# A change to a kernel

A Trainium2 kernel in raw Bass. Each change is traced through the code before it is run; then its result is given, and at the end why.

## The inputs

The reference program's inputs, by name, type and shape:

~~~text
L0_attn_x: float32 [2, 2048, 512]
L0_attn_q_w: float32 [512, 512]
L0_attn_k_w: float32 [32, 512]
L0_attn_v_w: float32 [32, 512]
L0_attn_o_w: float32 [512, 512]
L0_ffn_router_logits: float32 [512, 8]
L0_ffn_gating_einsum: float32 [8, 2, 512, 512]
L0_ffn_linear: float32 [8, 512, 512]
L0_ffn_per_expert_scale: float32 [8]
L0_ffn_router_scale: float32 [512]
L1_attn_W_in: float32 [512, 1536]
L1_attn_b_in: float32 [1536]
L1_attn_W_out: float32 [512, 512]
L1_attn_b_out: float32 [512]
L1_attn_gamma: float32 [512]
L1_attn_beta: float32 [512]
L1_ffn_gate_w: float32 [1408, 512]
L1_ffn_up_w: float32 [1408, 512]
L1_ffn_down_w: float32 [512, 1408]
L1_ffn_gate_s: float32 [1408]
L1_ffn_up_s: float32 [1408]
L1_ffn_down_s: float32 [512]
~~~

## The kernel

This version passes the check below. Parts that the changes do not touch are left out, as marked.

~~~python
from contextlib import ExitStack
import concourse.bass as bass
from concourse import mybir
F32 = mybir.dt.float32
F32R = mybir.dt.float32r
I32 = mybir.dt.int32
U32 = mybir.dt.uint32
ALU = mybir.AluOpType
ACT = mybir.ActivationFunctionType
AX = mybir.AxisListType
P = 128
B, S, D = 2, 2048, 512
T = B * S
NT = T // P
DC = D // P
E, H = 8, 512
# ... lines 17 to 20 left out
HEADS, HD = 16, 32
INTER = 1408
IC = INTER // P
# ... lines 24 to 28 left out
class Memory:
# ... lines 30 to 33 left out
    def sb(self, name, shape, dt=F32):
        return self.ctx.enter_context(self.nc.sbuf_tensor(f"{self.stage}_{name}", shape, dt))
    def ps(self, name, shape, dt=F32):
        return self.ctx.enter_context(self.nc.psum_tensor(f"{self.stage}_{name}_ps", shape, dt))
    def sem(self, name):
        handle = self.nc.alloc_semaphore(f"{self.stage}_{name}_sem")
        self.sems_held.append(handle)
# ... lines 41 to 45 left out
    def sems(self, name, n):
        return [self.sem(f"{name}{k}") for k in range(n)]
# ... lines 48 to 64 left out
def setup_stage(nc, const):
    with ExitStack() as ctx:
        mem = Memory(nc, ctx, "setup")
# ... lines 68 to 70 left out
        def _(pool):
            pool.memset(const["ident"][:], 0.0).then_inc(filled, 1)
            pool.memset(const["before"][:], 1.0).then_inc(filled, 1)
            pool.memset(const["ones"][:], 1.0).then_inc(filled, 1)
# ... lines 75 to 81 left out
def routing_stage(nc, stage, const, x, scale, logits_w, expert_scale, w_experts, box, yn, plan):
    with ExitStack() as ctx:
        mem = Memory(nc, ctx, stage)
# ... lines 85 to 106 left out
        both = lgT[:, (4 + 2 * TOPK) * W:(5 + 2 * TOPK) * W, :].rearrange("p w (e t) -> p (w e) t", t=NT)
# ... lines 108 to 131 left out
        x_in, y_st, raw_in = mem.sems("x_in", NX), mem.sems("y_st", NX), mem.sems("raw_in", WPIECES)
        whi_rdy, neg_rdy, wlo_in, next_in = mem.sem("whi_rdy"), mem.sem("neg_rdy"), mem.sems("wlo_in", 2), mem.sem("next_in")
# ... lines 134 to 141 left out
        def piece(buf, n):
            return buf[:, n * WPIECE:(n + 1) * WPIECE]
        @block.sync
        def _(sp):
# ... lines 146 to 159 left out
            for n in range(2 * WPIECES):
                arrived = raw_in[n] if n < WPIECES else next_in
                sp.dma_start(piece(box["lo"], n).bitcast(F32), w_experts[n // WPIECES, :, n % WPIECES, :]).then_inc(arrived, 16)
# ... lines 163 to 166 left out
        def _(pool):
# ... lines 168 to 193 left out
            for n in range(WPIECES):
                pool.wait_ge(neg_rdy, n + 1)
                pool.dma_start(piece(box["lo"], n).bitcast(F32), box["raw"][:, n % 2, :], accum_op=ALU.add).then_inc(wlo_in[n % 2], 16)
# ... lines 197 to 199 left out
        def _(act):
# ... lines 201 to 203 left out
            def step(t, k, i, last):
# ... lines 205 to 207 left out
                act.activation(yT[:, k % 2, :], tr[:, k % 2, :], ACT.Copy).then_inc(yT_rdy, 1)
                if not (isinstance(t, int) and t == 0):
                    keep(t - 1, (k - 1) % 2)
            def keep(t, k):
                act.wait_ge(lgT_rdy, t + 1)
                act.activation(lgT[0:E, bass.ds(t, 1), :], lgT_ps[k].unsqueeze(1), ACT.Copy).then_inc(lgT_kept, 1)
# ... lines 214 to 220 left out
            for n in range(WPIECES):
                act.wait_ge(raw_in[n], 16)
                act.activation(piece(box["hi"], n), piece(box["lo"], n).bitcast(F32), ACT.Copy).then_inc(whi_rdy, 1)
# ... lines 224 to 226 left out
                act.activation(box["raw"][:, n % 2, :], piece(box["hi"], n).bitcast(F32), ACT.Copy, scale=-1.0).then_inc(neg_rdy, 1)
        @block.tensor
        def _(pe):
# ... lines 230 to 262 left out
            for h, es in enumerate(halves):
                pe.matmul(count_ps[:, es], totals[:, h, :], inside[:], start=True, stop=True, skip_group_check=True)
                ins = pe.matmul(pre_ps[:, es, :], totals[:, h, :], within[:], start=False, stop=True, skip_group_check=True)
            ins.then_inc(ranked, 1)
            pe.wait_ge(tab_rdy, 4)
            for c in range(5):
                ins = pe.matmul(tab_ps[:, c, :], tabf[0:SLOT_TILES, c:c + 1], const["ident"][0:SLOT_TILES, 0:SLOT_TILES], start=True, stop=True, skip_group_check=True)
# ... lines 270 to 277 left out
        def _(dve):
# ... lines 279 to 298 left out
            def step(t, k, i, last):
                ahead = not (last and k == NX - 1)
# ... lines 301 to 305 left out
                dve.reciprocal(rstd[:, bass.ds(t, 1)], sd[:, bass.ds(t, 1)]).then_inc(rstd_rdy, 1)
# ... lines 307 to 320 left out
            then(dve.reciprocal(small["rr"][:], small["msd"][:]))
# ... lines 322 to 326 left out
            def best(values, top, at, onehot):
# ... lines 328 to 330 left out
                then(dve.tensor_reduce(at[:], wide["cand"][:], AX.X, ALU.min))
                then(dve.tensor_tensor(onehot[:], spread(at[:], E), spread(iota_e[:], NT, 1), ALU.is_equal))
# ... lines 333 to 355 left out
            dve.tensor_copy(plan["slot"][:].rearrange("p k t -> p (k t)"), slotf[:])
# ... lines 357 to 384 left out
            for row, column in enumerate((2, 3, 1, 4)):
# ... lines 386 to 388 left out
            then(dve.reciprocal(share[:, 0, :], small["den"][:]))
# ... lines 390 to 393 left out
def expert_stage(nc, stage, const, yn, ys, w_experts, box, plan):
    with ExitStack() as ctx:
        mem = Memory(nc, ctx, stage)
        w_hi, w_lo, raw = box["hi"], box["lo"], box["raw"]
        AHEAD = 4
# ... lines 399 to 409 left out
        at = mem.ps("at", [P, 2, H])
        dn = mem.ps("dn", [P, 2, D])
        raw_in, w_rdy, hi_w = mem.sems("raw_in", 2), mem.sem("w_rdy"), mem.sem("hi_w")
        rows_rdy, x_in, st, hi_next = mem.sem("rows_rdy"), mem.sems("x_in", AHEAD), mem.sems("st", 2), mem.sem("hi_next")
# ... lines 414 to 420 left out
        def _(pool):
# ... lines 422 to 431 left out
            def load(e, n):
                pool.dma_start(raw[:, n % 2, :], w_experts[bass.ds(e, 1), :, n, :].rearrange("a p m -> (a p) m")).then_inc(raw_in[n % 2], 16)
            def refill(j, e):
                with pool.If(e > 0):
                    off = pool.value_load(plan["next"][0:1, 2, bass.ds(j, 1)], min_val=0, max_val=WPIECES * WPIECE)
                    after = pool.value_load(plan["next"][0:1, 1, bass.ds(j, 1)], min_val=0, max_val=E - 1)
                    read = pool.value_load(plan["next"][0:1, 3, bass.ds(j, 1)], min_val=0, max_val=E - 3)
                    pool.wait_ge(dn_rdy, j + 3 - LAG)
                    for n in range(WPIECES):
                        pool.wait_ge(raw_in[n % 2], read * (16 * WPIECES // 2) + 16 * (n // 2 + 1))
                        part = bass.ds(off + n * WPIECE, WPIECE)
                        pool.tensor_tensor(w_hi[:, part], raw[:, n % 2, :], const["ones"][:, 0:1].to_broadcast([P, WPIECE]), ALU.mult).then_inc(hi_w, 1)
                        pool.wait_ge(hi_w, read * WPIECES + (n + 1))
                        pool.tensor_tensor(w_lo[:, part], raw[:, n % 2, :], w_hi[:, part].bitcast(F32), ALU.subtract).then_inc(w_rdy, 1)
# ... lines 446 to 448 left out
                        else:
                            load(after, n + 2 - WPIECES)
# ... lines 451 to 455 left out
            for n in range(WPIECES):
                part = slice((WPIECES + n) * WPIECE, (WPIECES + n + 1) * WPIECE)
                raw_part = w_lo[:, part].bitcast(F32)
                pool.tensor_tensor(w_hi[:, part], raw_part, const["ones"][:, 0:1].to_broadcast([P, WPIECE]), ALU.mult).then_inc(hi_next, 1)
# ... lines 460 to 471 left out
        def _(sp):
            sp.sem_inc(st[0], 16)
            sp.sem_inc(st[1], 16)
            def step(j, k, i, last):
# ... lines 476 to 481 left out
        def _(pe):
            warm(pe, const, tr[:, 0, 0:P], 10)
            used = pe.value_load(plan["used"][0:1, 0:1], min_val=FULL, max_val=NTL)
            def where_used(j, matmuls, done):
                if isinstance(j, int) and j >= FULL:
                    with pe.If(used > j):
                        matmuls()
                    with pe.Else():
                        pe.sem_inc(done, 1)
# ... lines 491 to 499 left out
            def up(j, k):
# ... lines 501 to 505 left out
                def matmuls():
                    for c in range(DC):
                        xh, xl = x_hi[:, k, c * P:(c + 1) * P], x_lo[:, k, c * P:(c + 1) * P]
                        for n, (a, w) in enumerate(((xh, w_hi), (xh, w_lo), (xl, w_hi))):
# ... lines 510 to 514 left out
            def turn_act(j, k):
                pe.wait_ge(ac_rdy, j + 2)
                pe.wait_ge(alo_rdy, j + 1)
                for c in range(DC):
                    ins = pe.transpose(at[:, k, c * P:(c + 1) * P], ac[:, k, c * P:(c + 1) * P], const["ident"][:])
                ins.then_inc(at_rdy, 1)
            def down(j, k):
                off = pe.value_load(plan["tile"][0:1, 1, bass.ds(j, 1)], min_val=0, max_val=WPIECES * WPIECE)
                pe.wait_ge(alo_rdy, j + 3)
                def matmuls():
                    for c in range(DC):
                        ah, al = a_hi[:, k, c * P:(c + 1) * P], a_lo[:, k, c * P:(c + 1) * P]
                        for n, (a, w) in enumerate(((ah, w_hi), (ah, w_lo), (al, w_hi))):
# ... lines 528 to 556 left out
        def _(act):
            def x_part(j, k):
                act.wait_ge(tr_rdy, j + 1)
                act.activation(x_hi[:, k, :], tr[:, k, :], ACT.Copy).then_inc(xhi_rdy, 1)
# ... lines 561 to 563 left out
            def a_part(j, k):
                act.wait_ge(at_rdy, j + 1)
                act.activation(a_hi[:, k, :], at[:, k, :], ACT.Copy).then_inc(ahi_rdy, 1)
            def out(j, k, i):
                act.wait_ge(dn_rdy, j + 3)
                act.wait_ge(st[k], 16 * (i + 1))
                act.activation(ob[:, k, :], dn[:, k, :], ACT.Copy).then_inc(ob_rdy, 1)
# ... lines 571 to 587 left out
        def _(dve):
# ... lines 589 to 594 left out
            def a_part(j, k):
                dve.wait_ge(ahi_rdy, j + 1)
                dve.tensor_tensor(a_lo[:, k, :], at[:, k, :], a_hi[:, k, :].bitcast(F32), ALU.subtract).then_inc(alo_rdy, 1)
# ... lines 598 to 610 left out
class Front:
    def __init__(self, mem, const, x, nx, ny, joined=None, x_new=None, ng=2):
        self.const, self.x, self.nx, self.ny, self.joined, self.x_to, self.ng = const, x, nx, ny, joined, x_new, ng
# ... lines 614 to 620 left out
        self.x_in = mem.sems("x_in", nx)
        (self.bn_rdy, self.mv_rdy, self.sd_rdy, self.rstd_rdy, self.y_rdy, self.tr_rdy, self.hi_rdy, self.lo_rdy) = (
            mem.sem(n) for n in ("bn_rdy", "mv_rdy", "sd_rdy", "rstd_rdy", "y_rdy", "tr_rdy", "hi_rdy", "lo_rdy"))
        if joined:
            self.gb = mem.sb("gb", [P, ng, TOPK, D])
            self.g_in = mem.sems("g_in", ng)
            self.x_st = mem.sems("x_st", nx)
# ... lines 628 to 643 left out
    def gather(self, pool, begin=0, end=NT):
        ys, plan = self.joined
        for t in range(begin, end):
            if t >= self.ng:
                pool.wait_ge(self.x_rdy, t - self.ng + 1)
            for k in range(TOPK):
                pool.indirect_dma_start(
                    self.gb[:, t % self.ng, k, :], None, ys, bass.IndirectOffsetOnAxis(ap=plan["slot"][:, k, t:t + 1], axis=0),
# ... lines 652 to 666 left out
    def first(self, dve):
# ... lines 668 to 670 left out
    def normalise(self, dve, t, k, i, ky, ahead):
# ... lines 672 to 678 left out
        dve.reciprocal(self.rstd[:, k % 2:k % 2 + 1], self.sd[:, k % 2:k % 2 + 1]).then_inc(self.rstd_rdy, 1)
# ... lines 680 to 695 left out
    def hi(self, act, t, k, to):
        act.wait_ge(self.tr_rdy, t + 1)
        act.activation(to, self.tr[:, k % 2, :].rearrange("p (c m) -> p c m", c=DC), ACT.Copy).then_inc(self.hi_rdy, 1)
    def lo(self, dve, t, k, to, hi):
        dve.wait_ge(self.hi_rdy, t + 1)
        dve.tensor_tensor(to, self.tr[:, k % 2, :].rearrange("p (c m) -> p c m", c=DC), hi.bitcast(F32), ALU.subtract).then_inc(self.lo_rdy, 1)
# ... lines 702 to 706 left out
def projection_stage(nc, stage, const, x, x_new, joined, q_w, k_w, v_w, q_parts, kst, v, spare):
    with ExitStack() as ctx:
        mem = Memory(nc, ctx, stage)
        ys, plan = joined
        NQ = HEADS * HD
        NG, QC = NT // GA, NQ // P
        NX, NGB, NY, NQB = 8, 6, 2, 4
        AHEAD = GA
# ... lines 715 to 723 left out
        wkv_hi, wkv_lo = mem.sb("wkv_hi", [P, DC, 4 * HD], F32R), mem.sb("wkv_lo", [P, DC, 4 * HD], F32R)
        q_hi, q_lo = mem.sb("q_hi", [P, NQB, QW], F32R), mem.sb("q_lo", [P, NQB, QW], F32R)
        vT = mem.sb("vT", [HD, QW])
# ... lines 727 to 729 left out
        v_ps = mem.ps("v", [P, GA, HD])
# ... lines 731 to 734 left out
        w_in, x_in, g_in, x_st, q_st = (mem.sems(n, k) for n, k in (("w_in", DC), ("x_in", NX), ("g_in", NGB), ("x_st", NX), ("q_st", NQB)))
# ... lines 736 to 739 left out
        def _(sp):
# ... lines 741 to 749 left out
            def query(s):
                g, m, k = s // QC, s % QC, s % NQB
                sp.wait_ge(sm["qlo_rdy"], s + 1)
                for n, part in enumerate((q_hi, q_lo)):
# ... lines 754 to 756 left out
            for n in range(3):
                sp.dma_start(raw_kv[:, :, n * HD:(n + 1) * HD], k_w).then_inc(sm["kv_in"], 16)
            sp.dma_start(raw_kv[:, :, 3 * HD:], v_w).then_inc(sm["kv_in"], 16)
# ... lines 760 to 781 left out
        def _(pool):
            def gather(t):
                if t >= NGB:
                    pool.wait_ge(sm["x_rdy"], t - NGB + 1)
                for k in range(TOPK):
                    pool.indirect_dma_start(
                        gb[:, t % NGB, k, :], None, ys, bass.IndirectOffsetOnAxis(ap=plan["slot"][:, k, t:t + 1], axis=0),
# ... lines 789 to 796 left out
        def _(pe):
# ... lines 798 to 804 left out
            def keys_values(g):
# ... lines 806 to 812 left out
                for c in range(DC):
                    for n, (a, b) in enumerate(products((wkv_hi[:, c, :], wkv_lo[:, c, :]), (y_hi[:, g2, c, :], y_lo[:, g2, c, :]))):
                        ins = pe.matmul(kv_ps[:], a, b, start=(c == 0 and n == 0), stop=(c == DC - 1 and n == 2))
                ins.then_inc(sm["kv_rdy"], 1)
            def query(s):
# ... lines 818 to 820 left out
                for c in range(DC):
# ... lines 822 to 824 left out
                    for n, (a, b) in enumerate(products(wq, (y_hi[:, g2, c, :], y_lo[:, g2, c, :]))):
                        ins = pe.matmul(q_ps[:, s % 2, :], a, b, start=(c == 0 and n == 0), stop=(c == DC - 1 and n == 2))
                ins.then_inc(sm["q_rdy"], 1)
            def values(g):
# ... lines 829 to 831 left out
                for j in range(GA):
                    ins = pe.transpose(v_ps[:, j, :], vT[:, j * P:(j + 1) * P], const["ident"][0:HD, 0:HD])
# ... lines 834 to 846 left out
        def _(act):
# ... lines 848 to 857 left out
            def high(t):
# ... lines 859 to 861 left out
                act.activation(tile_of(y_hi, t), tr[:, t % 2, :].rearrange("p (c m) -> p c m", c=DC), ACT.Copy).then_inc(sm["hi_rdy"], 1)
            def weights_kv():
                act.wait_ge(sm["kv_in"], 64)
                act.activation(wkv_hi[:], raw_kv, ACT.Copy).then_inc(sm["kvhi_rdy"], 1)
            def weights_q(c):
                act.wait_ge(w_in[c], 16)
                act.activation(wq_hi[:, c, :], raw_q[:, c, :], ACT.Copy).then_inc(sm["qwhi_rdy"], 1)
            def keys_values(g):
                act.wait_ge(sm["kv_rdy"], g + 1)
                act.activation(kst[0:3 * HD, g * QW:(g + 1) * QW], kv_ps[0:3 * HD, :], ACT.Copy).then_inc(sm["khi_rdy"], 1)
                if g:
                    act.wait_ge(sm["v_rdy"], g)
                act.activation(vT[:], kv_ps[3 * HD:, :], ACT.Copy).then_inc(sm["vT_rdy"], 1)
            def values(g):
                act.wait_ge(sm["v_rdy"], g + 1)
                act.activation(v[:, g * GA:(g + 1) * GA, :], v_ps[:], ACT.Copy).then_inc(sm["v_kept"], 1)
            def query(s):
# ... lines 879 to 882 left out
                act.activation(q_hi[:, k, :], q_ps[:, s % 2, :], ACT.Copy).then_inc(sm["qhi_rdy"], 1)
# ... lines 884 to 919 left out
        def _(dve):
# ... lines 921 to 932 left out
            def scales(t):
# ... lines 934 to 937 left out
                dve.reciprocal(rs[:, k:k + 1], sd[:, k:k + 1]).then_inc(sm["rs_rdy"], 1)
# ... lines 939 to 949 left out
            def keys(g):
                dve.wait_ge(sm["khi_rdy"], g + 1)
                kl = kst[HD:2 * HD, g * QW:(g + 1) * QW]
                dve.tensor_tensor(kl, kv_ps[HD:2 * HD, :], kl.bitcast(F32), ALU.subtract).then_inc(sm["klo_rdy"], 1)
# ... lines 954 to 983 left out
                if s + AHEAD + 3 < NT:
                    front(s + AHEAD + 3)
                if s + AHEAD + 2 < NT:
                    scales(s + AHEAD + 2)
                if s + AHEAD < NT:
                    low(s + AHEAD)
                if s % QC == 1:
                    keys(s // QC)
                if s:
                    query(s - 1)
            query(NT - 1)
QT = S // P
HALF = HEADS // 2
UNITS = 2 * QT
BATCH = 4
SBANKS, MBANKS = 3, 4
LEAD = 24
# ... lines 1001 to 1009 stand in the diff
def attention_stage(nc, stage, const, q_parts, kst, v, attn, o_w, w_hi, w_lo):
    with ExitStack() as ctx:
# ... lines 1012 to 1031 stand in the diff
                                 "p_rdy", "pv_rdy", "pair_rdy", "sum_rdy", "inv_rdy", "o_rdy",
                                 "vals_kept", "sums_kept"))
        block = ctx.enter_context(nc.Block())
        N = B * QT
        HALVES = 2 * N
        BATCHES = N * UNITS // BATCH
# ... lines 1038 to 1044 stand in the diff
            return half if at == 0 and i == 3 and 0 <= half < HALVES else None
        am_use = []
        for c in range(-LEAD // BATCH, BATCHES):
            for i in range(2 * BATCH):
                if 2 * (c * BATCH + LEAD) + i < PIECES_ALL:
                    am_use.append(("max", 2 * (c * BATCH + LEAD) + i))
# ... lines 1051 to 1066 stand in the diff
                n, h = divmod(x, 2)
                k = n % 2
                for r, part in enumerate((0, 0, 1)):
                    src = q_parts[part, h * HALF * HD:(h + 1) * HALF * HD, n * P:(n + 1) * P].rearrange("(h d) q -> d h q", d=HD)
                    sp.dma_start(qst[r * HD:(r + 1) * HD, k, h * HALF:(h + 1) * HALF, :].bitcast(F32), src).then_inc(q_in[k][h], 16)
            def maxima(x):
                n, h = divmod(x, 2)
                sp.wait_ge(mT_kept, x + 1)
                for part in range(2):
                    row = KROWS + part
                    sp.dma_start(qst[row:row + 1, n % 2, h * HALF:(h + 1) * HALF, :].bitcast(F32),
                                 mT[part * HALF:(part + 1) * HALF, :]).then_inc(m_in[h], 16)
            for x in range(4):
                load(x)
            for c in range(DC):
                sp.dma_start(raw[:, c, :], o_w[:, c, :]).then_inc(w_in, 16)
            maxima(0)
            for x in range(HALVES):
                if x + 1 < HALVES:
                    maxima(x + 1)
                if x + 4 < HALVES:
# ... lines 1088 to 1090 left out
        def _(pe):
# ... lines 1092 to 1098 left out
            def score(s):
                half, r = divmod(s, HPIECES)
                n, h = divmod(half, 2)
                kt, g = divmod(r, 2)
# ... lines 1103 to 1105 left out
                hh = h * HALF + g * 4
                o = (n // QT) * S + kt * P
                pe.matmul(sc[:, s % SBANKS, :], kst[0:KROWS + 2, o:o + P], qst[0:KROWS + 2, n % 2, hh:hh + 4, :],
                          start=True, stop=True).then_inc(s_rdy, 1)
            def maxi(a):
                half, r = divmod(a, HPIECES)
                n, h = divmod(half, 2)
                hd, block = divmod(r, KBLOCKS)
                if r == 0:
                    pe.wait_ge(q_in[n % 2][h], (n // 2) * 48 + 48)
                bank = am_bank(("max", a))
                o = (n // QT) * S + block * 4 * P
                pe.matmul(am[:, bank, :], qst[0:KROWS, n % 2, h * HALF + hd, :], kst[0:KROWS, o:o + 4 * P],
                          start=True, stop=True).then_inc(am_rdy, 1)
            def turn(half):
                pe.wait_ge(ms_rdy, half + 1)
                bank = am_bank(("turn", half))
                pe.transpose(am[0:2 * HALF, bank, 0:P], msplit[:].rearrange("p s h -> p (s h)").bitcast(F32),
                             const["ident"][:]).then_inc(mT_rdy, 1)
            def values(u):
                half, kt = divmod(u, QT)
                n = half // 2
                pe.wait_ge(p_rdy, SBANKS + 2 * u + 2)
                for j in range(4):
# ... lines 1130 to 1146 stand in the diff
                        score(s)
                for i in range(2 * BATCH):
                    a, s = 2 * (c * BATCH + LEAD) + i, 2 * c * BATCH + SBANKS + i
                    if a < PIECES_ALL:
                        maxi(a)
                    if turn_due(c, i) is not None:
                        turn(turn_due(c, i))
                    if c >= 0 and s < PIECES_ALL:
                        score(s)
# ... lines 1156 to 1172 stand in the diff
            act.sem_inc(pair_rdy, RING // 2)
            act.wait_ge(w_in, 16 * DC)
# ... lines 1175 to 1190 stand in the diff
                if g == 0:
                    act.wait_ge(pv_rdy, u + 1)
                    if u % 2 == 0:
                        act.wait_ge(pair_rdy, u // 2 + 1)
                act.activation(pt[:, u % RING, g * 4 * P:(g + 1) * 4 * P], sc[:, s % SBANKS, :], ACT.Exp, scale=HD ** -0.5).then_inc(p_rdy, 1)
                c, i = divmod(s + 1 - AHEAD, 2 * BATCH)
# ... lines 1197 to 1220 stand in the diff
            def maxi(a):
                half, r = divmod(a, HPIECES)
                hd, block = divmod(r, KBLOCKS)
                hh = (half % 2) * HALF + hd
                dve.wait_ge(am_rdy, a + 1)
                dve.tensor_reduce(mx[:, hh, block:block + 1], am[:, am_slot["max", a] % MBANKS, :], AX.X, ALU.max).then_inc(mx_rdy, 1)
            def split(half):
                h = half % 2
                dve.wait_ge(mx_rdy, HPIECES * (half + 1))
                dve.tensor_reduce(neg[:], mx[:, h * HALF:(h + 1) * HALF, :], AX.X, ALU.max, negate=True).then_inc(neg_rdy, 1)
                dve.wait_ge(mT_rdy, half + 1)
                dve.tensor_reduce(msplit[:, 0, :], mx[:, h * HALF:(h + 1) * HALF, :], AX.X, ALU.max, negate=True).then_inc(neg_rdy, 1)
                dve.wait_ge(neg_rdy, 2 * half + 2)
                dve.tensor_tensor(msplit[:, 1, :], neg[:], msplit[:, 0, :].bitcast(F32), ALU.subtract).then_inc(ms_rdy, 1)
            def keep(half):
                n, h = divmod(half, 2)
                dve.wait_ge(mT_rdy, half + 2)
                if half:
                    dve.wait_ge(m_in[1 - h], n * 32 + (32 if h else 0))
                dve.tensor_copy(mT[:], am[0:2 * HALF, am_slot["turn", half] % MBANKS, 0:P]).then_inc(mT_kept, 1)
            def shares(half, piece):
                if piece == 0:
                    dve.wait_ge(sums_kept, half + 1)
# ... lines 1244 to 1255 stand in the diff
                    if a < PIECES_ALL:
                        maxi(a)
                    if turn_due(c, i) is not None:
                        keep(turn_due(c, i))
# ... lines 1260 to 1272 stand in the diff
    with ExitStack() as ctx:
        mem = Memory(nc, ctx, stage)
        NX = 4
        a_hi = mem.sb("a_hi", [P, 2, D], F32R)
        a_lo = mem.sb("a_lo", [P, 2, D], F32R)
        xb = mem.sb("xb", [P, NX, D])
        ob = mem.sb("ob", [P, 2, D])
        pr = mem.ps("pr", [P, 2, D])
        x_in, st = mem.sems("x_in", NX), mem.sems("st", 2)
        hi_rdy, lo_rdy, pr_rdy, ob_rdy = (mem.sem(n) for n in ("hi_rdy", "lo_rdy", "pr_rdy", "ob_rdy"))
        block = ctx.enter_context(nc.Block())
        def rows(t):
            return attn[:, bass.ds(t, 1)].rearrange("p a h m -> p a (h m)")
        @block.sync
        def _(sp):
            def load(t, k):
                sp.dma_start(xb[:, k, :], x[bass.ds(t * P, P), :]).then_inc(x_in[k], 16)
            for k in range(2):
# ... lines 1291 to 1293 left out
            def step(t, k, i, last):
                sp.wait_ge(ob_rdy, t + 3)
                sp.dma_start(x_new[bass.ds(t * P, P), :], ob[:, k % 2, :]).then_inc(st[k % 2], 16)
                if not last:
# ... lines 1298 to 1302 left out
        def _(act):
            act.sem_inc(pr_rdy, 2)
            def step(t, k, i, last):
                act.wait_ge(pr_rdy, t + 1)
                act.activation(a_hi[:, k % 2, :].unsqueeze(1), rows(t), ACT.Copy).then_inc(hi_rdy, 1)
            looped(act, NT, NX, step)
        @block.vector
        def _(dve):
# ... lines 1311 to 1314 left out
            def step(t, k, i, last):
                if not (last and k == NX - 1):
# ... lines 1317 to 1323 left out
        def _(pe):
            pe.sem_inc(ob_rdy, 2)
            def step(t, k, i, last):
                pe.wait_ge(lo_rdy, t + 1)
                pe.wait_ge(ob_rdy, t + 1)
                for c in range(DC):
                    cut = slice(c * P, (c + 1) * P)
                    for n, (a, b) in enumerate(products((a_hi[:, k % 2, cut], a_lo[:, k % 2, cut]), (w_hi[:, c, :], w_lo[:, c, :]))):
# ... lines 1332 to 1336 left out
def ffn_stage(nc, stage, const, x, x_new, joined, w_gate, w_up, w_down, gate_s, up_s, down_s, x_out):
    with ExitStack() as ctx:
        mem = Memory(nc, ctx, stage)
        f = Front(mem, const, x, 2 * GF, GF, joined, x_new)
        with nc.sbuf_tensor(f"{stage}_raw", [P, 3, IC, D], F32) as raw:
            raw_g, raw_u, raw_d = raw[:, 0], raw[:, 1], raw[:, 2]
# ... lines 1343 to 1347 left out
        HALVES = -(-IC // 2)
        rb, ob = mem.sb("rb", [P, GF, D]), mem.sb("ob", [P, GF, D])
        gs, us, ds_ = mem.sb("gs", [P, IC]), mem.sb("us", [P, IC]), mem.sb("ds", [P, D])
        diff, total, flag = mem.sb("diff", [P, 3 * HALVES]), mem.sb("total", [P, 1]), mem.sb("flag", [1, 1], I32)
        gu = mem.ps("gu", [P, 2, 2, FW])
        dn = mem.ps("dn", [P, GF, D])
        gu_in, d_in = mem.sems("gu_in", IC), mem.sems("d_in", IC)
# ... lines 1355 to 1357 left out
        r_in, st = mem.sems("r_in", GF), mem.sems("st", GF)
        gu_rdy, sg_rdy, h_rdy, hhi_rdy, hlo_rdy, dn_rdy, o_half, o_rdy = (
            mem.sem(n) for n in ("gu_rdy", "sg_rdy", "h_rdy", "hhi_rdy", "hlo_rdy", "dn_rdy", "o_half", "o_rdy"))
# ... lines 1361 to 1363 left out
        AHEAD = 3
# ... lines 1365 to 1370 left out
        def downs(m):
            per = -(-IC // (AHEAD + 1))
            first = (m + AHEAD - IC) * per
            return range(first, min(first + per, IC)) if m + AHEAD >= IC else range(0)
# ... lines 1375 to 1379 left out
        def _(sp):
            for t in range(GF):
                f.load(sp, t, t)
            for m in range(IC):
                for to, w in ((raw_g, w_gate), (raw_u, w_up)):
                    sp.dma_start(to[:, m, :], w[:, m, :]).then_inc(gu_in[m], 16)
                if m == 0:
                    for to, src in ((gs, gate_s), (us, up_s)):
                        sp.dma_start(to[:], src).then_inc(s_in, 16)
# ... lines 1389 to 1401 left out
            for g in range(NG):
                for j in range(GF):
                    sp.wait_ge(o_rdy, g * GF + (j + 1))
# ... lines 1405 to 1409 left out
                for j in range(GF):
                    sp.wait_ge(o_rdy, g * GF + (j + 3))
# ... lines 1412 to 1434 left out
        def _(pe):
            f.free(pe)
            pe.sem_inc(h_rdy, 2)
            pe.sem_inc(o_rdy, 2)
# ... lines 1439 to 1444 left out
            def up(g, g2, m, low):
                k = (g2 * IC + m) % 2
                pe.wait_ge(h_rdy, g * IC + (m + 1))
                for q, (hi, lo) in enumerate(((wg_hi, wg_lo), (wu_hi, wu_lo))):
                    for c in range(DC):
                        ab = passes((y_hi[:, g2, c, :], y_lo[:, g2, c, :]), (hi[:, m, c * P:(c + 1) * P], lo[:, m, c * P:(c + 1) * P]), low)
                        for n, (y, w) in enumerate(ab):
                            ins = pe.matmul(gu[:, k, q, :], w, y, start=(c == 0 and n == 0), stop=(c == DC - 1 and n == len(ab) - 1))
                ins.then_inc(gu_rdy, 1)
            def compare():
                pe.wait_ge(diff_rdy, 2)
                pe.wait_ge(h_rdy, IC + 1)
                pe.matmul(gu[0:1, 1, 0, 0:1], const["ones"][:, 0:1], total[:], start=True, stop=True).then_inc(diff_rdy, 1)
            def down(g, j, low, first=False):
                pe.wait_ge(o_rdy, g * GF + (j + 1))
                for m in range(IC):
                    if j == 0:
                        pe.wait_ge(hlo_rdy, g * IC + (m + 3))
                    if first and j == 0:
                        pe.wait_ge(wlo_rdy, DOWN + m + 1)
                    if first and j == 1 and m == COMPARE_AT:
# ... lines 1466 to 1468 left out
                    for n, (a, b) in enumerate(ab):
# ... lines 1470 to 1499 left out
        def _(act):
# ... lines 1501 to 1503 left out
            def high(m):
                act.wait_ge(gu_in[m], 32)
                act.activation(wu_hi[:, m, :], raw_u[:, m, :], ACT.Copy).then_inc(whi_u, 1)
# ... lines 1507 to 1520 left out
            def part(g, m):
                act.wait_ge(h_rdy, g * IC + (m + 3))
                act.activation(h_hi[:, m, :], hf[:, (g * IC + m) % 2, :], ACT.Copy).then_inc(hhi_rdy, 1)
# ... lines 1524 to 1550 left out
            for q in range(HALVES):
                if q == HALVES - 2:
# ... lines 1553 to 1570 left out
        def _(dve):
# ... lines 1572 to 1592 left out
            def output(g, j):
# ... lines 1594 to 1599 left out
                dve.tensor_tensor(ob[:, j, :], ob[:, j, :], rb[:, j, :], ALU.add).then_inc(o_rdy, 1)
            f.first(dve)
# ... lines 1602 to 1643 left out
            dve.wait_ge(cmp_rdy, 3 * HALVES)
# ... lines 1645 to 1666 left out
def keyvalue_stage(nc, stage, const, x, w_kv, w_qT, w_out, b_kv, b_q, b_out, gamma, beta, beta_row, angles, x_out):
    with ExitStack() as ctx:
        mem = Memory(nc, ctx, stage)
        NB = QT
# ... lines 1671 to 1680 left out
        raw = mem.sb("raw", [P, 2 * DC, D])
# ... lines 1682 to 1685 left out
        aw, weighed, qb_w = raw[:, 0:DC, :], raw[:, DC:2 * DC, :], raw[:, DC, :].rearrange("p (c f) -> p c f", f=P)
# ... lines 1687 to 1697 left out
        asum, half, afac = mem.sb("asum", [P, DC]), mem.sb("half", [P, 1]), mem.sb("afac", [P, DC])
# ... lines 1699 to 1702 left out
        names = ("small_in", "bkv_in", "wo_in", "bo_in", "eps_rdy", "bet_rdy", "bk_rdy", "bk_kept", "whi_rdy", "wlo_rdy",
# ... lines 1704 to 1706 left out
                 "b_kept", "xy_rdy", "ohi_rdy", "olo_rdy", "o_rdy", "o_half", "ob_rdy")
        sm = {n: mem.sem(n) for n in names}
        w_in, x_in, xs_in, cs_in, o_st = (mem.sems(n, k) for n, k in (("w_in", DC), ("x_in", 2), ("xs_in", NX), ("cs_in", 2), ("o_st", 2)))
# ... lines 1710 to 1714 left out
        def _(sp):
# ... lines 1716 to 1721 left out
            for to, src in ((gam, gamma), (bet, beta), (bq, b_q)):
                sp.dma_start(to[:], src).then_inc(sm["small_in"], 16)
# ... lines 1724 to 1729 left out
            for t in range(NT):
# ... lines 1731 to 1733 left out
                if t == 0:
                    for to, src in ((bet_row, beta_row.partition_broadcast(P)), (wq[:], w_qT), (wo[:], w_out)):
                        sp.dma_start(to, src).then_inc(sm["wo_in"], 16)
# ... lines 1737 to 1760 left out
        def _(pe):
# ... lines 1762 to 1770 left out
            def keysvalues(t):
# ... lines 1772 to 1778 left out
                for c in range(DC):
# ... lines 1780 to 1783 left out
                    for h in range(2):
                        w = (wk_hi[:, c, h * D:(h + 1) * D], wk_lo[:, c, h * D:(h + 1) * D])
                        for n, (a, bb) in enumerate(products((t_hi[:, k, c * P:(c + 1) * P], t_lo[:, k, c * P:(c + 1) * P]), w)):
                            ins = pe.matmul(kv_ps[:, k, h, :], a, bb, start=(c == 0 and n == 0), stop=(c == DC - 1 and n == 2))
                ins.then_inc(sm["kv_rdy"], 1)
            def bias(c):
                pe.wait_ge(sm["bet_rdy"], DC)
                pe.wait_ge(w_in[c], 16)
                for h in range(2):
                    ins = pe.matmul(kv_ps[:, 1, h, :], bet_w[:, c, :], raw[:, c * 2 + h, :], start=(c == 0), stop=(c == DC - 1))
                if c == DC - 1:
                    ins.then_inc(sm["bk_rdy"], 1)
            def sums(b):
                pe.wait_ge(sm["acc_rdy"], (b + 1) * NB)
                if b:
                    pe.wait_ge(sm["a_kept"], b)
                for c in range(DC):
                    ins = pe.matmul(a_ps[:, c:c + 1], acc[:, b, c * P:(c + 1) * P], const["ones"][:, 0:1], start=True, stop=True)
                ins.then_inc(sm["a_rdy"], 1)
# ... lines 1803 to 1818 left out
            def out(t):
# ... lines 1820 to 1829 left out
                for c in range(DC):
                    for n, (a, bb) in enumerate(products((t_hi[:, k, c * P:(c + 1) * P], t_lo[:, k, c * P:(c + 1) * P]), (m_hi[b][:, c, :], m_lo[b][:, c, :]))):
                        ins = pe.matmul(kv_ps[:, o // 2, o % 2, :], a, bb, start=(c == 0 and n == 0), stop=(c == DC - 1 and n == 2))
                ins.then_inc(sm["o_rdy"], 1)
# ... lines 1834 to 1837 left out
            for t in range(NT):
                if t + 2 < NT:
                    turn(t + 2)
                if t == SUMS_AT + 1:
                    sums(0)
# ... lines 1843 to 1848 left out
            for t in range(NT):
                out(t)
                if t == 0:
                    sums(1)
# ... lines 1853 to 1857 left out
        def _(pool):
            for c in range(DC):
                pool.dma_start(raw[:, 2 * c:2 * c + 2, :], w_kv[:, 2 * c:2 * c + 2, :]).then_inc(w_in[c], 16)
# ... lines 1861 to 1881 left out
        def _(act):
# ... lines 1883 to 1895 left out
            def high(t):
# ... lines 1897 to 1900 left out
                act.activation(t_hi[:, k, :], tr[:, k, :], ACT.Copy).then_inc(sm["thi_rdy"], 1)
            def keep(t):
                act.activation(yT[:, t, :], tr[:, t % 2, :], ACT.Copy).then_inc(sm["yT_rdy"], 1)
            def weight(c):
                act.wait_ge(w_in[c], 16)
                act.activation(wk_hi[:, c, :], raw[:, 2 * c:2 * c + 2, :].rearrange("p h d -> p (h d)"), ACT.Copy, scale=gam[:, c:c + 1]).then_inc(sm["whi_rdy"], 1)
# ... lines 1907 to 1915 left out
            def mixed(b, m):
                act.wait_ge(sm["m_rdy"], b * DC + m + 1)
                act.activation(m_hi[b][:, m, :], m_ps[:], ACT.Copy, scale=gam[:, m:m + 1]).then_inc(sm["mhi_rdy"], 1)
            def high_again(t):
                if t < 2:
                    act.wait_ge(sm["kv_rdy"], NT - 1 + t)
                else:
                    act.wait_ge(sm["o_rdy"], t - 1)
                act.activation(t_hi[:, t % 2, :], yT[:, t, :], ACT.Copy).then_inc(sm["ohi_rdy"], 1)
# ... lines 1925 to 1954 left out
            def whole(t):
# ... lines 1956 to 1958 left out
            whole(0)
            for t in range(NT):
                if t + 2 < NT:
                    high_again(t + 2)
                if t + 1 < NT:
                    whole(t + 1)
# ... lines 1965 to 1967 left out
        def _(dve):
# ... lines 1969 to 1977 left out
            def scales(t):
# ... lines 1979 to 1982 left out
                dve.reciprocal(rs[:, k, :], sd[:, k, :]).then_inc(sm["rs_rdy"], 1)
# ... lines 1984 to 1990 left out
            def weight(c):
                dve.wait_ge(sm["whi_rdy"], c + 1)
                dve.scalar_tensor_tensor(wk_lo[:, c, :], raw[:, 2 * c:2 * c + 2, :].rearrange("p h d -> p (h d)"), gam[:, c:c + 1], wk_hi[:, c, :].bitcast(F32),
# ... lines 1994 to 2009 left out
            def gather(t):
                k, b = t % 2, t // NB
                dve.wait_ge(sm["nrm_rdy"], t + 1)
                dve.reciprocal(rn[:], nrm[:, k, :]).then_inc(sm["rn_rdy"], 1)
# ... lines 2014 to 2037 left out
            def query_bias(t):
# ... lines 2039 to 2048 left out
                elif t == 4 + 2 * DC:
# ... lines 2050 to 2052 left out
                    for c in range(DC):
                        dve.tensor_scalar(qb_w[:, c, :], const["ones"][:], qb[:, c:c + 1], None, ALU.mult).then_inc(sm["qbw_rdy"], 1)
# ... lines 2055 to 2067 left out
            for c in range(DC):
                dve.tensor_scalar(bet_w[:, c, :], const["ones"][:], bet[:, c:c + 1], None, ALU.mult).then_inc(sm["bet_rdy"], 1)
# ... lines 2070 to 2106 left out
            for t in range(NT):
                b, k, o = t // NB, t % 2, t % 4
                dve.wait_ge(sm["o_rdy"], t + 1)
# ... lines 2110 to 2126 left out
def build(nc, a, out):
# ... lines 2128 to 2132 left out
    with ExitStack() as ctx:
        mem = Memory(nc, ctx, "all")
        const = {"ident": mem.sb("ident", [P, P]), "before": mem.sb("before", [P, P]), "ones": mem.sb("ones", [P, P]), "eps": mem.sb("eps", [P, 1])}
        plan = {"slot": mem.sb("slot", [P, TOPK, NT], U32), "weight": mem.sb("weight", [P, TOPK, NT])}
# ... lines 2137 to 2141 left out
                       "raw": held.sb("raw", [P, 2, WPIECE])}
# ... lines 2143 to 2149 left out
        with ExitStack() as attended:
            outputs = Memory(nc, attended, "attended")
            attn = outputs.sb("attn", [P, NT, 2, 2 * P])
# ... lines 2153 to 2201 left out
~~~

## The check

Each version is built for the chip and then run in the instruction-level simulator with its race detector on. The run must end, and the outputs must be finite and agree with the reference within bounds. A version can fail by a data race, a semaphore race, a deadlock, NaN or inf, wrong values, a read of memory that it has not written, or a refusal by the build. The simulator fills memory that was never written with NaN and refuses most reads of bytes that still belong to an earlier tile.

## Change 1, to the kernel above

~~~diff
--- before.py
+++ after.py
@@ -1001,9 +1001,8 @@
 RING = 8
 PAIRS = UNITS // 2
 HPAIRS = PAIRS // 2
-QUADS = (1, 3, 5)
-LAG_QUAD = 3
-LAG_SUM = 2
+SETS = 3
+FOLD_AFTER = (4, 7, 10, 13)
 KBLOCKS = S // (4 * P)
 PIECES = 4
 KROWS = 3 * HD
@@ -1012,20 +1011,21 @@
         mem = Memory(nc, ctx, stage)
         qst = mem.sb("qst", [P, 2, HEADS, P], F32R)
         pt = mem.sb("pt", [P, RING, HALF * P])
-        pairs = mem.sb("pairs", [P, HPAIRS, HALF * P])
+        pairs = mem.sb("pairs", [P, SETS * 2 + HPAIRS - 2, HALF * P])
         mx = mem.sb("mx", [P, HEADS, KBLOCKS])
         neg = mem.sb("neg", [P, HALF])
         msplit = mem.sb("msplit", [P, 2, HALF], F32R)
         mT = mem.sb("mT", [2 * HALF, P])
         inv = mem.sb("inv", [P, 2 * P])
-        raw = mem.sb("raw", [P, DC, D])
-        kept = mem.sb("kept", [P, 2, 2, 2 * P])
+        vals = mem.sb("vals", [P, SETS, 2 * P])
+        whole = mem.sb("whole", [P, 2, 2 * P])
+        raw = attn[:, NT - DC:NT, :, :].rearrange("p c h q -> p c (h q)")
         sc = mem.ps("sc", [P, SBANKS, 4 * P])
         am = mem.ps("am", [P, MBANKS, 4 * P])
         pv = mem.ps("pv", [P, 2, 2 * P])
         q_in = [mem.sems(f"q_in{k}_", 2) for k in range(2)]
         m_in = mem.sems("m_in", 2)
-        quad_in = mem.sems("quad_in", len(QUADS))
+        fold_in = mem.sems("fold_in", len(FOLD_AFTER))
         w_in, whi_rdy = mem.sem("w_in"), mem.sem("whi_rdy")
         am_rdy, mx_rdy, neg_rdy, ms_rdy, mT_rdy, mT_kept, s_rdy, p_rdy, pv_rdy, pair_rdy, sum_rdy, inv_rdy, o_rdy, vals_kept, sums_kept = (
             mem.sem(n) for n in ("am_rdy", "mx_rdy", "neg_rdy", "ms_rdy", "mT_rdy", "mT_kept", "s_rdy",
@@ -1038,7 +1038,6 @@
         PIECES_ALL = 2 * N * UNITS
         HPIECES = 2 * QT
         PER_HALF = QT // BATCH
-        SUMS = len(QUADS) + HPAIRS - 1 - QUADS[-1]
         AHEAD = 2 * BATCH + SBANKS
         def turn_due(c, i):
             half, at = divmod(c + 2, PER_HALF)
@@ -1051,16 +1050,8 @@
                 if turn_due(c, i) is not None:
                     am_use.append(("turn", turn_due(c, i)))
         am_slot = {use: k for k, use in enumerate(am_use)}
-        def batch_sums(c):
-            due = []
-            for p in range(c * BATCH // 2, (c + 1) * BATCH // 2):
-                for lag in (LAG_QUAD, LAG_SUM):
-                    half, j = divmod(p - lag, HPAIRS)
-                    if 0 <= half < HALVES and (j in QUADS if lag == LAG_QUAD else j > QUADS[-1]):
-                        due.append((half, j))
-            return due
-        def sums_until(half, j):
-            return half * SUMS + (QUADS.index(j | 1) + 1 if j <= QUADS[-1] else len(QUADS) + j - QUADS[-1])
+        def slot(half, j):
+            return 2 * (half % SETS) + j if j < 2 else 2 * SETS + j - 2
         @block.sync
         def _(sp):
             def load(x):
@@ -1130,17 +1121,15 @@
                     ins = pe.matmul(pv[HD * j:HD * (j + 1), 0, :], v[:, (n // QT) * QT + kt, :], pt[:, u % RING, 2 * P * j:2 * P * (j + 1)],
                                     start=(kt == 0), stop=(kt == QT - 1), skip_group_check=True)
                 ins.then_inc(pv_rdy, 1)
-            def sums(half, j):
-                if j in QUADS:
-                    pe.wait_ge(quad_in[QUADS.index(j)], 16 * (half + 1))
-                    slot = j - 1
-                else:
-                    pe.wait_ge(pair_rdy, RING // 2 + half * HPAIRS + j + 1)
-                    slot = j
+            def add_up(half, j, first, last):
                 for i in range(4):
-                    ins = pe.matmul(pv[HD * i:HD * (i + 1), 1, :], const["ones"][:, 0:HD], pairs[:, slot, 2 * P * i:2 * P * (i + 1)],
-                                    start=False, stop=(j == HPAIRS - 1), skip_group_check=True)
-                ins.then_inc(sum_rdy, 1)
+                    ins = pe.matmul(pv[HD * i:HD * (i + 1), 1, :], const["ones"][:, 0:HD], pairs[:, slot(half, j), 2 * P * i:2 * P * (i + 1)],
+                                    start=first, stop=last, skip_group_check=True)
+                if last:
+                    ins.then_inc(sum_rdy, 1)
+            def sums(half):
+                pe.wait_ge(fold_in[-1], 16 * (half + 1))
+                add_up(half, 0, False, True)
             for c in range(-LEAD // BATCH, BATCHES):
                 if c == 0:
                     for s in range(SBANKS):
@@ -1156,17 +1145,20 @@
                 if c < 0:
                     continue
                 half, at = divmod(c, PER_HALF)
-                if at == 0 and half:
+                if at == 0 and half >= 1:
                     pe.wait_ge(vals_kept, half)
-                if at == 1 and half:
-                    pe.wait_ge(sums_kept, half)
-                for done, j in batch_sums(c):
-                    sums(done, j)
+                if at == 1 and half >= 2:
+                    pe.wait_ge(sums_kept, half - 1)
+                if at == 0 and half >= 2:
+                    sums(half - 2)
                 for u in range(c * BATCH, (c + 1) * BATCH):
                     values(u)
             pe.wait_ge(vals_kept, HALVES)
-            for done, j in batch_sums(BATCHES):
-                sums(done, j)
+            sums(HALVES - 2)
+            pe.wait_ge(sums_kept, HALVES - 1)
+            for j in range(HPAIRS):
+                pe.wait_ge(pair_rdy, RING // 2 + (HALVES - 1) * HPAIRS + j + 1)
+                add_up(HALVES - 1, j, j == 0, j == HPAIRS - 1)
         @block.scalar
         def _(act):
             act.sem_inc(pv_rdy, RING)
@@ -1175,16 +1167,16 @@
             for c in range(DC):
                 act.activation(w_hi[:, c, :], raw[:, c, :], ACT.Copy).then_inc(whi_rdy, 1)
             def keep_values(half):
-                if half >= 2:
-                    act.wait_ge(o_rdy, half - 1)
+                if half >= SETS:
+                    act.wait_ge(o_rdy, half - SETS + 1)
                 act.wait_ge(pv_rdy, RING + QT * (half + 1))
-                act.activation(kept[:, half % 2, 0, :], pv[:, 0, :], ACT.Copy).then_inc(vals_kept, 1)
+                act.activation(vals[:, half % SETS, :], pv[:, 0, :], ACT.Copy).then_inc(vals_kept, 1)
             def keep_sums(half):
                 if half >= 2:
                     act.wait_ge(inv_rdy, PIECES * (half - 1))
-                act.wait_ge(sum_rdy, SUMS * (half + 1))
-                act.wait_ge(pv_rdy, RING + min(QT * (half + 1) + BATCH, N * UNITS))
-                act.activation(kept[:, half % 2, 1, :], pv[:, 1, :], ACT.Copy).then_inc(sums_kept, 1)
+                act.wait_ge(sum_rdy, half + 1)
+                act.wait_ge(pv_rdy, RING + min(QT * (half + 2) + BATCH, N * UNITS))
+                act.activation(whole[:, half % 2, :], pv[:, 1, :], ACT.Copy).then_inc(sums_kept, 1)
             for s in range(PIECES_ALL):
                 u, g = divmod(s, 2)
                 act.wait_ge(s_rdy, s + 1)
@@ -1197,24 +1189,39 @@
                 half, at = divmod(c, PER_HALF)
                 if i == 0 and at == PER_HALF - 1 and half >= 0:
                     keep_values(half)
-                if i == 0 and at == 0 and half > 0:
-                    keep_sums(half - 1)
+                if i == 0 and at == 0 and half >= 2:
+                    keep_sums(half - 2)
             keep_values(HALVES - 1)
+            keep_sums(HALVES - 2)
             keep_sums(HALVES - 1)
         @block.gpsimd
         def _(pool):
             for c in range(DC):
                 pool.wait_ge(whi_rdy, c + 1)
                 pool.tensor_tensor(w_lo[:, c, :], raw[:, c, :], w_hi[:, c, :].bitcast(F32), ALU.subtract)
+            def fold(half, k):
+                if not 0 <= half < HALVES - 1:
+                    return
+                to = slot(half, 0)
+                if k:
+                    pool.wait_ge(fold_in[k - 1], 16 * (half + 1))
+                if k < len(FOLD_AFTER) - 1:
+                    pool.wait_ge(pair_rdy, RING // 2 + half * HPAIRS + 2 * k + 4)
+                    put, get = pairs[:, to:to + 2, :], pairs[:, slot(half, 2 * k + 2):slot(half, 2 * k + 2) + 2, :]
+                else:
+                    put, get = pairs[:, to, :], pairs[:, to + 1, :]
+                pool.dma_start(put, get, accum_op=ALU.add).then_inc(fold_in[k], 16)
             for p in range(N * PAIRS):
                 half, j = divmod(p, HPAIRS)
-                if half:
-                    pool.wait_ge(sum_rdy, sums_until(half - 1, j))
+                if j == 0 and half >= SETS:
+                    pool.wait_ge(sum_rdy, half - SETS + 1)
+                if j >= 2 and j % 2 == 0 and half:
+                    pool.wait_ge(fold_in[j // 2 - 1], 16 * half)
                 pool.wait_ge(p_rdy, SBANKS + 4 * p + 4)
-                pool.tensor_tensor(pairs[:, j, :], pt[:, 2 * p % RING, :], pt[:, (2 * p + 1) % RING, :], ALU.add).then_inc(pair_rdy, 1)
-                if j in QUADS:
-                    pool.wait_ge(pair_rdy, RING // 2 + p + 1)
-                    pool.dma_start(pairs[:, j - 1, :], pairs[:, j, :], accum_op=ALU.add).then_inc(quad_in[QUADS.index(j)], 16)
+                pool.tensor_tensor(pairs[:, slot(half, j), :], pt[:, 2 * p % RING, :], pt[:, (2 * p + 1) % RING, :], ALU.add).then_inc(pair_rdy, 1)
+                for k, after in enumerate(FOLD_AFTER):
+                    if j == after % HPAIRS:
+                        fold(half - after // HPAIRS, k)
         @block.vector
         def _(dve):
             dve.sem_inc(mT_rdy, 1)
@@ -1244,12 +1251,12 @@
                     if half:
                         dve.wait_ge(o_rdy, half)
                 cut = slice(2 * P // PIECES * piece, 2 * P // PIECES * (piece + 1))
-                dve.reciprocal(inv[:, cut], kept[:, half % 2, 1, cut]).then_inc(inv_rdy, 1)
+                dve.reciprocal(inv[:, cut], whole[:, half % 2, cut]).then_inc(inv_rdy, 1)
             def output(half):
                 n, h = divmod(half, 2)
                 dve.wait_ge(inv_rdy, PIECES * (half + 1))
                 dve.wait_ge(vals_kept, half + 1)
-                dve.tensor_tensor(attn[:, n, h, :], kept[:, h, 0, :], inv[:], ALU.mult).then_inc(o_rdy, 1)
+                dve.tensor_tensor(attn[:, n, h, :], vals[:, half % SETS, :], inv[:], ALU.mult).then_inc(o_rdy, 1)
             for c in range(-LEAD // BATCH, BATCHES):
                 for i in range(2 * BATCH):
                     a = 2 * (c * BATCH + LEAD) + i
@@ -1260,13 +1267,13 @@
                 half, at = divmod(c + 3, PER_HALF)
                 if at == 0 and 0 <= half < HALVES:
                     split(half)
-                half, at = divmod(c - PER_HALF - 1, PER_HALF)
+                half, at = divmod(c - 2 * PER_HALF - 1, PER_HALF)
                 if half >= 0:
                     shares(half, at)
                     if at == PIECES - 1:
                         output(half)
-            for half in range((BATCHES - PER_HALF - 1) // PER_HALF, HALVES):
-                for piece in range(max(0, BATCHES - PER_HALF * (half + 1) - 1), PIECES):
+            for half in range((BATCHES - 2 * PER_HALF - 1) // PER_HALF, HALVES):
+                for piece in range(max(0, BATCHES - PER_HALF * (half + 2) - 1), PIECES):
                     shares(half, piece)
                 output(half)
 def output_stage(nc, stage, const, attn, w_hi, w_lo, x, x_new):
~~~

### Trace

1. The hunks, in order.
- Constants: QUADS, LAG_QUAD and LAG_SUM go; SETS = 3 and FOLD_AFTER = (4, 7, 10, 13) come.
- Buffers: `pairs` goes from 8 to 3*2+8-2 = 12 slots; `kept` is split into `vals` (3 slots) and `whole` (2); `raw` becomes a view of attn tiles 28..31; `quad_in` becomes `fold_in`, four semaphores.
- Helpers: SUMS, `batch_sums` and `sums_until` go; `slot` comes.
- PE: one sum group per half, two halves late; the last half is summed from all 8 pairs.
- ACT: `keep_values` and `keep_sums` get new slots and counts, with a two-half lag.
- Pool: `fold` DMAs, with new waits before pair writes.
- DVE: `whole`/`vals` operands; shares lag 2*PER_HALF+1 batches; new tail ranges.

2. Numbers: QT 16, HALVES 64, BATCHES 256, PER_HALF 4, HPAIRS 8, RING 8, SBANKS 3, AHEAD 11, PIECES_ALL 2048.

3. Does space hold? Stage bytes per partition: qst 16384, pt 32768, pairs 49152, mx 256, neg 32, msplit 64, mT 512, inv 1024, vals 3072, whole 2048, giving 105312. Growth is 16384+5120-8192-4096 = 9216. With attn at 65536 this is 170848. Inferring kst 16384, v 4096 and w_hi/w_lo 8192 each gives 207712; ident, before, ones and eps add about 1540 and slot/weight 512, so about 209764 against about 208 KiB. The margin is about 3 KB. The allocations of kst, w_hi, w_lo and further plan entries are in left out lines, so this stays an uncertainty.

4. Slots. `slot(h, 0..1)` = 2(h%3), +1, so 0..5. `slot(h, 2..7)` = 6..11. Pool at half 0: j=2 and j=3 write 6 and 7. After j=4, `fold(0,0)` waits pair_rdy 4+0+4 = 8, meaning pairs 0..3 are done given ACT's initial 4, and adds 6,7 into 0,1. After j=7, `fold(0,1)` waits fold_in[0] >= 16 and pair_rdy 10, and adds 8,9. At half 1, j=2, `fold(0,2)` waits fold_in[1] and pair_rdy 12, and adds 10,11. At half 1, j=5, `fold(0,3)` waits fold_in[2] and adds slot 1 into slot 0. Destination chains never overlap in flight, as the Trainium skill (DMA page) demands of accumulating DMAs: a completion wait sits between each two.

5. Does Pool overwrite a slot a fold still reads? Half 1, j=2 waits fold_in[0] >= 16; j=4 waits fold_in[1] >= 16, issued at half 0, j=7; j=6 waits fold_in[2] >= 16, issued at half 1, j=2, earlier in the queue. Odd j follow their even neighbour's wait. Each fold is issued before the wait on it, so no self-block either.

6. Set reuse: half 3, j=0 waits sum_rdy >= 1, the sum of half 0. PE issued that after fold_in[3] >= 16, so `fold(0,3)`'s read of slot 1 is over too. Half 63 waits sum_rdy >= 61, which frees set 0 from half 60.

7. Can two DMAs share a semaphore in flight? For k=0..2 Pool itself waits before the next use. For k=3, `fold(h+1,3)` comes at half h+2, j=5, with no direct Pool wait on fold_in[3]. Its p_rdy wait covers unit 16(h+2)+11. ACT's exp of that unit waited for values of unit 16(h+2)+3, which PE issues after `sums(h)` waited on fold_in[3]. The increments are ordered.

8. PSUM bits. pv is 2*256*4 = 2048 bytes, one bank. `add_up(h, 0, False, True)` at half h+2 needs clear bits in columns 256..511. Values kt=0 of half h+1 uses start=True in every quadrant, clearing the whole bank's bits; the previous sum, of h-1, was issued before that clear. So `sums(h)` overwrites. At half 2 the clear came from unit 16. The next kt=0 clears bits but, by the Trainium skill's PSUM page, not data, so the late read still sees the sum.

9. Bank collisions. PE at half h, at==0 waits vals_kept >= h, so ACT's value copy is over before `sums(h-2)`. `keep_sums(h-2)` waits pv_rdy RING+16h+4, that is, after PE's first batch of half h; PE at at==1 waits sums_kept >= h-1. PE is idle on pv while ACT reads. For h=2: pv_rdy 44, sums_kept 1. Counts agree.

10. Deadlock? ACT at c=4h, i=0 has issued exp s = 8c+10, so p_rdy is enough for units up to 4c+3; `keep_sums(h-2)` needs values only to there. PE `sums(h-2)` needs the fold after pair (h-1, 5), whose exps are pieces below 32h-8, already issued. `keep_values(h)` at c=4h+3 waits o_rdy >= h-2, i.e. `output(h-3)`, at DVE c=4(h-3)+12 = 4h, earlier. DVE's shares(h) starts at c=4h+9, and needs keep_sums(h), at ACT c=4h+8; PE values of batch 4h+8 need only earlier DVE work. `keep_sums(h)` waits inv_rdy 4(h-1), finished at DVE c=4h+4. No cycle appears.

11. Tails. ACT's last c is (2048-11)//8 = 254, so keep_values stops at half 62 (c=251), then half 63 follows; keep_sums stops at 61 (c=252), then 62 and 63 follow. PE: vals_kept 64, `sums(62)` with fold_in[3] >= 1008; `fold(62,3)` is issued at half 63, j=5. Then sums_kept >= 63, and eight add_ups with start only on j=0. `fold` returns for half 63, so all its pairs stay intact. sum_rdy ends at 64, which `keep_sums(63)` waits for.

12. DVE tail: the loop ends at c-9 = 246, half 61, piece 2. The tail range starts at 247//4 = 61; pieces start at 256-252-1 = 3, then 0 for 62 and 63. Nothing is skipped or doubled.

13. `raw` over attn[28..31]: is it overwritten while read? DMA fills it and ACT waits w_in 64; ACT's reads signal whi_rdy. Pool's w_lo subtractions carry no increment, but precede its pair additions. By the Trainium skill (GPSIMD page) each core takes its next instruction only after its share of the current one, so a completed pair_rdy pair implies they ended. The DVE write of tile 28 follows half 56's sums, which derive from those pairs through fold_in, sum_rdy, sums_kept and inv_rdy. The shape (h q) = 512 = D matches.

14. `vals` reuse: slot h%3 is guarded by o_rdy >= h-2. `whole` reuse: h%2, guarded by inv_rdy. Operands are legal: fold views are SBUF to SBUF, F32, issued from Pool, with 2048 elements per partition, and step partitions only in dim 0.

15. Nothing found breaks. The riskiest new access is PE's read of slot(h,0) after four chained accumulations; `pe.wait_ge(fold_in[-1], 16 * (half + 1))` closes it. The residual doubt is the SBUF total, with about 3 KB to spare on inferred sizes. The forecast is a pass.

Verdict before the run: it passes the check (chance of passing: 84 in 100).

### Result

The version passed the check. It also gave the right result on a Trainium2 chip.

## Why change 1 passed

A near version failed with a data race:

~~~text
PsumBankConflict: PSUM bank conflict (core 0): Activation READ(attend_pv_ps) and the earlier PE WRITE(attend_pv_ps) both use PSUM bank 7, partitions 0-31, and nothing orders them: the earlier instruction is PE instruction #12543 and engine Activation is only synchronized with PE instructions through #12542.
Prior Instruction I-22168 :  PE Matmult wait:S[attend_fold_in3_sem]>=1008 out=[dt.float32@attend_pv_ps_set+256:[[512, 32], [1, 256]]] in=[dt.float32@attend_pairs_set+4096:[[12288, 128], [1, 256]], dt.float32@all_ones_set:[[128, 128], [1, 32]]] start_tensor_calc=False stop_tensor_calc=True tile_size=(128, 32) tile_position=(0, 0) 
[cut]
~~~

From that version to this one:

~~~diff
--- before.py
+++ after.py
@@ -1154,6 +1154,6 @@
                 for u in range(c * BATCH, (c + 1) * BATCH):
                     values(u)
+            pe.wait_ge(vals_kept, HALVES)
             sums(HALVES - 2)
-            pe.wait_ge(vals_kept, HALVES)
             pe.wait_ge(sums_kept, HALVES - 1)
             for j in range(HPAIRS):
~~~

The place most easily broken is the tail of the PE program. `pv` is 2 × 256 × 4 = 2048 bytes, one PSUM bank, so the value half `pv[:, 0, :]` and the sum half `pv[:, 1, :]` share it. After the last values, `keep_values(63)` waits pv_rdy 8 + 16·64 = 1032 and reads `pv[:, 0, :]`. `sums(HALVES - 2)` writes `pv[:, 1, :]`. Here `pe.wait_ge(vals_kept, HALVES)` stands before it, so all 64 value copies are complete first.

The near version put that wait after the sum. Its message names PE #12543, with fold_in3 >= 1008 = 16·63, output offset 256 and pairs offset 4096, which is `slot(62, 0)` = 4: the first matmul of `sums(62)`. Activation was synchronised only through #12542, likely the last value matmul; the reader is likely `keep_values(63)`, whose line is not printed. Disjoint columns do not help: the Trainium skill's PSUM page says two engines on one bank and quadrant collide, and message and page agree.

Inside the loop, `pe.wait_ge(vals_kept, half)` precedes `sums(half - 2)`, and `sums_kept` guards the other copy: `keep_sums` waits until the first batch is over, and PE waits at `at == 1`. In the tail `sums_kept >= 63` holds off the last `add_up`.

The trace in hindsight. The forecast was right. Step 9 decided it: it found the one-bank hazard and closed both ACT copies inside the loop. Step 11 recorded vals_kept 64 ahead of `sums(62)` but did not say that this order keeps ACT's last value read off the bank, and step 15 named the fold read as the riskiest access instead.

Step 14 is false in "with 2048 elements per partition": the k = 3 fold uses `pairs[:, to, :]`, 1024 elements. The remaining counts hold when recomputed.

Step 3 rested on allocations in left-out lines; the build settles that the buffers fit, though not the margin of about 3 KB. The result also settles the doubts over the fold chain and deadlock for these runs.

To carry over. When a change moves accumulation groups that share a PSUM bank and quadrant with another engine's copies, check the code after the loop as well as inside it: each PE write must be ordered, here by a wait, after every copy of that bank and quadrant that may still run, even a copy of other columns.
